# A change to a kernel

A Trainium2 kernel in raw Bass. Each change is traced through the code before it is run; then its result is given, and at the end why.

## The inputs

From the reference program:

~~~python
kernel_name = 'mk_xattn_seq_d2_seqx_r2_98df86'
~~~

The reference program's inputs, by name, type and shape:

~~~text
x: float32 [16, 256, 512]
ctx_1024: float32 [16, 256, 512]
mask_BxSxS2_bk0: bool [16, 256, 256]
L0_xattn_qn_w: float32 [512]
L0_xattn_qn_b: float32 [512]
L0_xattn_cn_w: float32 [512]
L0_xattn_cn_b: float32 [512]
L0_xattn_n2_w: float32 [512]
L0_xattn_n2_b: float32 [512]
L0_xattn_q_w: float32 [512, 512]
L0_xattn_kv_w: float32 [512, 1024]
L0_xattn_proj_w: float32 [512, 512]
L0_xattn_proj_b: float32 [512]
L0_xattn_fc1_w: float32 [512, 2048]
L0_xattn_fc1_b: float32 [2048]
L0_xattn_fc2_w: float32 [2048, 512]
L0_xattn_fc2_b: float32 [512]
L1_xattn_Wq1: float32 [16, 512, 32]
L1_xattn_Wk1: float32 [16, 512, 32]
L1_xattn_Wv1: float32 [16, 512, 32]
L1_xattn_Wq2: float32 [16, 512, 32]
L1_xattn_Wk2: float32 [16, 512, 32]
L1_xattn_Wv2: float32 [16, 512, 32]
L1_xattn_ln1_g: float32 [512]
L1_xattn_ln1_b: float32 [512]
L1_xattn_ln2_g: float32 [512]
L1_xattn_ln2_b: float32 [512]
L1_xattn_ln3_g: float32 [512]
L1_xattn_ln3_b: float32 [512]
L1_xattn_fc1_w: float32 [512, 512]
L1_xattn_fc1_b: float32 [512]
L1_xattn_fc2_w: float32 [512, 512]
L1_xattn_fc2_b: float32 [512]
~~~

## The kernel

This version passes the check below. Parts that the changes do not touch are left out, as marked.

~~~python
import math
from contextlib import ExitStack
import numpy as np
import concourse.bass as bass
from concourse import mybir
F32 = mybir.dt.float32
F32R = mybir.dt.float32r
# ... lines 8 to 13 stand in the diff
P = 128
B, S, C = 16, 256, 512
H = 16
DH = C // H
KC = C // P
HC = P // DH
TT = S // P
HID = 4 * C
EPS = 1e-5
SCALE = float(DH) ** -0.5
# ... lines 24 to 29 stand in the diff
QUADS = P // QUAD
MLP_NT = 4
MLP_TURNS = B * S // (MLP_NT * P)
class Chain:
# ... lines 34 to 46 left out
    def hold(self, s):
        hold(self.eng, self.sem, self.base + self.k, s)
# ... lines 49 to 56 left out
def hold(eng, sem, value, s):
    eng.wait_ge(sem, value)
    eng.sem_inc(s["held"], 1)
# ... lines 60 to 67 left out
        self.nc.clear_and_free_semaphores(list(self.values()))
BASE = 16512
KB = 1024
# ... lines 71 to 77 stand in the diff
        assert self.end <= ROOM_END
    def __call__(self, name, shape, dt=F32):
        t = self.nc.alloc_sbuf_tensor_at(f"{self.kind}_{name}", shape, dt, offset=BASE + self.at)
        self.at += (math.prod(shape[1:]) * SIZE[dt] + 31) // 32 * 32
        assert self.at <= self.end, (self.kind, name)
        return t
class Common:
    def __init__(self, nc):
# ... lines 86 to 88 left out
        self.key = r("key", [P, S])
        self.iota = r("iota", [P, S], I32)
        self.own_head = r("own_head", [P, P])
# ... lines 92 to 97 stand in the diff
        return [ctx.enter_context(nc.psum_tensor(f"{kind}_{name}", [P, 512], F32)) for name in names]
OPENING, OPENED, ROOM = "opening", "opened", "room"
def side_by_side(phase, following):
    opened = following is None
    for word in phase:
        if word == ROOM and not opened:
            opened = next(following) == OPENED
# ... lines 105 to 110 stand in the diff
        for n, (a, c) in enumerate(PASSES):
            last = pe.matmul(out, lhs(k, a), rhs(k, c), start=(k == 0 and n == 0),
                             stop=(k == KC - 1 and n == len(PASSES) - 1))
    return last
def attention_phase(nc, kind, x_src, ctx_src, mask_src, dst, mats, vecs, common, last):
    masked_ctx, causal, cross = kind == "mask", kind == "causal", kind == "cross"
    lengths = not masked_ctx
    two = not causal
    NP = 4 if two else 2
# ... lines 120 to 131 left out
    def room(start, size):
        return Room(nc, kind, start, size)
# ... lines 134 to 138 left out
    if masked_ctx:
# ... lines 140 to 145 left out
        r = room(REST + 60 * KB, 12 * KB)
        quads = [r(f"{n}_by_quads", [P, TT * 4, P]) for n in ("x", "c")]
        t32.insert(0, r("x_turned", [P, 2, 2, S]))
        r = room(4 * SLOT, SLOT)
# ... lines 150 to 162 stand in the diff
        rs32 = r("rs32", [P, TT, 2 * HC, DH])
        wcol = r("wcol", [P, 4, KC])
        wraw = r("wraw", [P, 4, QUADS])
        sums = r("sums", [P, KC // 2, TT, 2 * HC])
        low = r("low", [P, 4, TT])
        rs = r("rs", [P, TT, 2 * HC])
        stats = r("stats", [P, 4, 6])
        mv = r("mv", [P, 4, 2])
# ... lines 171 to 177 stand in the diff
        prob = rest("prob", [P, 4, TT, S])
        x_in = rest("x_in", [P, TT, C])
        z = rest("z", [P, TT, C])
        res = rest("res", [P, TT, C])
        r = room(3 * SLOT, SLOT)
        QK = r("qk_parts", [P, 2, 4, S], F32R)
        V = r("v", [P, TT, H, DH])
        OT = [r("ot0", [P, S])]
        sums = r("sums", [P, KC // 2, TT, 2 * HC])
        low = r("low", [P, 4, TT])
# ... lines 188 to 207 left out
    if causal:
# ... lines 209 to 213 left out
        raw = [room(REST + at * KB, 8 * KB)(f"raw{i}", [P, KC, C])[:] for i, at in enumerate((44, 52, 36))]
    if cross:
# ... lines 216 to 228 left out
        stage = r("stage", [P, KC, C])
        raw = [stage[:]] + [r(f"raw{i}", [P, KC, C])[:] for i in (1, 2)]
# ... lines 231 to 240 left out
    where = dict(zip(
        {"mask": ("SC0", "SC1", "SC2", "SC3", "PT", "O", "W0", "W1"),
         "causal": ("SC0", "SC1", "W1", "O", "SC2", "SC3", "W0", "PT"),
         "cross": ("SC0", "SC1", "W0", "O", "SC2", "SC3", "W1", "PT")}[kind],
        banks(nc, kind, {
            "mask": ("scores0", "scores1", "scores2", "scores3", "probsT", "attended", "work0", "work1"),
# ... lines 247 to 252 stand in the diff
    def t_bank(b, k):
        if cross and isinstance(b, int) and b == 0:
# ... lines 255 to 266 left out
    POST_BANK = (W1, O) if cross else (SC[2], O)
    def shared(b):
        return isinstance(b, int) and (masked_ctx and b == B - 1 or cross and b == 0)
    def probs_bank(b, u):
# ... lines 271 to 276 stand in the diff
        if masked_ctx:
            return [(wraw[:, i, :], v) for i, v in enumerate(vecs[0:4])]
# ... lines 279 to 284 left out
    WIDTH = (P, S) if causal else (S, S)
    FROM = (0, P) if causal else (0, S)
    def sync(sp):
# ... lines 288 to 304 left out
        def rows_by_quads(b):
            if not isinstance(b, int) or b > 2:
                hold(sp, s["t_ps"], NP * (b - 1) + 2, s)
            for t in range(TT):
                at = x_src[bass.ds(b, 1), t * P:(t + 1) * P]
# ... lines 310 to 313 left out
        def rows_to_see(b):
            hold(sp, s["x_seen"], b, s)
            if isinstance(b, int) and b <= 2:
                sp.wait_ge(s["t_ps"], NP * b)
# ... lines 318 to 343 left out
        def store(b):
            hold(sp, s["out_ready"], b + 1, s)
            sp.dma_start(tokens(dst, b), (res if masked_ctx else y)[:]).then_inc(stored, IT)
        def load_matrix(i):
            if i >= 3 and cross:
                sp.wait_ge(s["w_lo_done"], KC * (i - 2))
            sp.dma_start(raw[i], (spread_rows if spread(i) else rows)(mats[i])).then_inc(s[f"stage_loaded{i}"], IT)
# ... lines 351 to 367 left out
        if causal:
            sp.wait_ge(last["t_lo"], KC * MLP_TURNS)
# ... lines 370 to 372 left out
            sp.wait_ge(last["x_biased"], MLP_NT * MLP_TURNS)
            sp.wait_ge(last["xn_ready"], MLP_NT * MLP_TURNS)
            load_matrix(2)
            sp.wait_ge(last["f2_step"], (HID // P - 1) * (MLP_TURNS - 1) + 4)
            load_vecs()
            yield OPENED
            sp.wait_ge(common.s["mlp_stored"], IT * MLP_TURNS)
# ... lines 380 to 402 left out
        def turn(b, prev=True, nxt=True, after=True, late=True):
            ending = cross and not nxt
            if ending and b == B - 1:
                sp.wait_ge(s["t_ps"], NP * B)
# ... lines 407 to 439 left out
        yield from turn(0, prev=False, late=False)
        yield from turn(1, late=False)
# ... lines 442 to 448 left out
        yield from turn(B, nxt=False, after=False)
# ... lines 450 to 455 left out
    def gpsimd(pool):
        def constants():
# ... lines 458 to 462 left out
            pool.affine_select(out=by_head, in_=by_head, compare_op=ALU.is_ge, fill=0.0, base=0,
                               pattern=[[-DH, HC], [0, DH]], channel_multiplier=1).then_inc(s["head_chain"], 1)
            pool.wait_ge(s["head_chain"], 2)
            pool.affine_select(out=by_head, in_=by_head, compare_op=ALU.is_ge, fill=0.0, base=DH - 1,
                               pattern=[[DH, HC], [0, DH]], channel_multiplier=-1).then_inc(s["head_chain"], 1)
# ... lines 468 to 476 left out
        if causal:
            pool.wait_ge(last["f2_step"], (HID // P - 1) * (MLP_TURNS - 1) + 4)
# ... lines 479 to 493 left out
        def gain(b, k):
            hold(pool, s["t_ps"], NP * b + k + 1, s)
            at = 2 * (k // 2)
            for i in range(2):
                ch = 2 * (k % 2) + i
                ins = pool.tensor_scalar(t32[k // 2][:, k % 2, i, :], t32[k // 2][:, k % 2, i, :],
                                         wcol[:, at, ch:ch + 1], wcol[:, at + 1, ch:ch + 1], ALU.mult, ALU.add)
            ins.then_inc(s["t_act"], 1)
        def turned_hi(b, k):
            if k % 2 == 0 and not (isinstance(b, int) and b == 0):
                pool.wait_ge(*((s["qk_ps"], KC * b) if k else (s["x_left"], b)))
# ... lines 505 to 510 stand in the diff
                pool.tensor_tensor(res[:, t], res[:, t], p_bias[:], ALU.add).then_inc(s["res_biased"], 1)
            pool.wait_ge(s["res_biased"], TT * b)
        def matrix_hi(i):
            pool.wait_ge(s[f"stage_loaded{i}"], IT)
            for k in range(KC):
                pool.tensor_copy(W[i][:, 0, k], raw[i][:, k]).then_inc(s["w_hi_done"], 1)
# ... lines 517 to 545 left out
        def last_norm(b):
# ... lines 547 to 550 left out
            for t in range(TT):
                ins = pool.tensor_scalar(y[:, t], (y if cross else res)[:, t], minus_mean[i][:, t:t + 1],
                                         rstd[i][:, t:t + 1], ALU.add, ALU.mult)
                ins.then_inc(s["normed"], 1)
            pool.wait_ge(s["normed"], TT * b)
            if causal:
                pool.sem_inc(s["res_free"], 1)
        def last_gain(b):
            gain, shift = (g3, b3) if cross else (g_rep, b_rep)
            for t in range(TT):
                pool.tensor_tensor(y[:, t], y[:, t], gain[:], ALU.mult).then_inc(s["gained"], 1)
# ... lines 562 to 566 left out
        def turn(b, prev=True, cur=True, nxt=True):
            if masked_ctx:
                if nxt:
                    normalise(b + 1)
                elif cur:
# ... lines 572 to 592 stand in the diff
                    query0(b, 1)
                    query0(b, 2)
# ... lines 595 to 637 left out
        if masked_ctx:
# ... lines 639 to 646 left out
            for t in range(TT):
                pool.tensor_scalar(c_in[:, t], c_in[:, t], minus_mean[:, TT + t:TT + t + 1],
                                   rstd[:, TT + t:TT + t + 1], ALU.add, ALU.mult).then_inc(s["x_ready"], 2)
# ... lines 650 to 672 left out
        yield from turn(0, prev=False)
# ... lines 674 to 681 left out
        yield from turn(B, cur=False, nxt=False)
# ... lines 683 to 685 left out
    def scalar(act):
# ... lines 687 to 691 left out
        def turned(b, k):
            act.wait_ge(s["t_ps"], NP * b + k + 1)
            if masked_ctx:
                at = 2 * (k // 2)
                for i in range(2):
                    ch = 2 * (k % 2) + i
                    ins = act.activation(t32[k // 2][:, k % 2, i, :], turned_rows(b, k)[:, i], ACT.Identity,
                                         scale=wcol[:, at, ch:ch + 1], bias=wcol[:, at + 1, ch:ch + 1])
                ins.then_inc(s["t_act"], 1)
                return
            if causal and k == 1 and (not isinstance(b, int) or b > 0):
                act.wait_ge(s["v_ps"], 2 * b)
            to = (xT if k < 2 else cT)[0][:, 2 * (k % 2):2 * (k % 2) + 2, :]
            act.activation(to, turned_rows(b, k), ACT.Copy).then_inc(s["t_hi"], 1)
        def qk(b, c):
# ... lines 707 to 715 left out
        def values(b, t):
            act.wait_ge(s["v_ps"], 2 * b + t + 1)
            if t == 0 and (not isinstance(b, int) or b > 0):
                act.wait_ge(s["av_done"], KC * b)
# ... lines 720 to 740 stand in the diff
        def attended(b, c, n=1):
            act.wait_ge(s["av_done"], KC * b + c + n)
            act.wait_ge(s["nan_done"], KC * b + c + n)
            for i in range(n):
                at = S * ((c + i) % 2)
                act.activation(OT[(c + i) % 2][:], O[:, at:at + S], ACT.Identity,
                               bias=nan0[:, (c + i) % KC:(c + i) % KC + 1]).then_inc(s["ot_done"], 1)
        def post_hi(b, p):
            if cross:
                act.wait_ge(s["post_ps"], 2 * (b - 1) + p + 1)
                for i in range(2):
                    ch = 2 * p + i
                    ins = act.activation(x2T[0][:, ch, :], POST_BANK[p][:, i * S:(i + 1) * S], ACT.Identity,
                                         scale=gb_col[:, 0, ch:ch + 1])
# ... lines 755 to 765 left out
        def relu(b, p):
            act.wait_ge(s["f1_ps"], 2 * (b - 1) + p + 1)
            act.wait_ge(s["bias_done"], 1)
            for i in range(2):
                m = 2 * p + i
                ins = act.activation(h32[:, m, :], (W0 if p else W1)[:, i * S:(i + 1) * S], ACT.Relu,
                                     bias=f1c[:, m:m + 1])
            ins.then_inc(s["f1_act"], 1)
        def mask_turn(b, prev, cur, nxt):
# ... lines 775 to 778 left out
            if prev:
                pair_kept(b, -1)
            if cur and prev:
                exps(b, 2)
# ... lines 783 to 791 stand in the diff
                post_hi(b, 1)
# ... lines 793 to 836 stand in the diff
            post_hi(b + 1, 0)
            if not nxt:
# ... lines 839 to 1039 left out
        if masked_ctx:
            act.wait_ge(s["first_rstd"], 2)
            for t in range(TT):
                act.activation(x_in[:, t], x_in[:, t], ACT.Identity, scale=rstd[:, t:t + 1],
                               bias=first_bias[:, t:t + 1]).then_inc(s["first_ready"], 1)
# ... lines 1045 to 1103 left out
    def vector(dve):
# ... lines 1105 to 1113 left out
        def turn_over(b, k):
            if masked_ctx:
                if k % 2 == 0:
                    dve.wait_ge(s[f"quads_loaded{k // 2}"], LOADS * b)
                dve.wait_ge(s["t_lo"], NP * (b - 1) + k + 1)
# ... lines 1119 to 1122 left out
            if cross:
# ... lines 1124 to 1128 left out
                dve.wait_ge(s["t_lo"], NP * (b - 1) + k + 1)
# ... lines 1130 to 1141 left out
            if isinstance(b, int) and b == 0:
                dve.wait_ge(last["t_act"], KC * MLP_TURNS)
            elif not isinstance(b, int) or b > 1:
                dve.wait_ge(s["t_lo"], NP * (b - 1) + k + 1)
# ... lines 1146 to 1148 left out
        def front(b):
            dve.wait_ge(s["x_loaded"], IT * (b + 1))
            if masked_ctx and isinstance(b, int) and b == 0:
                for i, sem in enumerate((s["first_var"], s["var_ready"])):
# ... lines 1153 to 1164 left out
                    dve.tensor_scalar(rstd[:, both], mv[:, both, 1], EPS, None, ALU.add).then_inc(sem, 1)
            elif masked_ctx:
# ... lines 1167 to 1176 left out
                dve.tensor_scalar(rstd[:], mv[:, :, 1], EPS, None, ALU.add).then_inc(s["var_ready"], 1)
# ... lines 1178 to 1183 left out
        def turned(b, k):
            dst_t = (xT if k < 2 else cT)
            sl = slice(2 * (k % 2), 2 * (k % 2) + 2)
            if masked_ctx:
                dve.wait_ge(s["t_hi"], NP * b + k + 1)
                dve.tensor_tensor(dst_t[1][:, sl, :], t32[k // 2][:, k % 2], dst_t[0][:, sl, :].bitcast(F32),
                                  ALU.subtract).then_inc(s["t_lo"], 1)
                return
            dve.wait_ge(s["t_hi"], NP * b + k + 1)
            dve.tensor_tensor(dst_t[1][:, sl, :], turned_rows(b, k), dst_t[0][:, sl, :].bitcast(F32), ALU.subtract
                              ).then_inc(s["t_lo"], 1)
        def qk_lo(b, c):
# ... lines 1196 to 1198 left out
            dve.tensor_tensor(QK[:, r, 0:4:3, :], G[:].rearrange("p (a s) -> p a s", a=2),
                              QK[:, r, 1:3, :].bitcast(F32), ALU.subtract).then_inc(s["qk_lo"], 1)
# ... lines 1201 to 1212 left out
        def mask_floats(b):
            dve.wait_ge(s["m_loaded"], IT * (b + 1))
            if not isinstance(b, int) or b > 0:
                dve.wait_ge(s["masked"], UNITS * b)
            dve.tensor_scalar(mask[:], m_in[:], F32_MAX, None, ALU.mult).then_inc(s["m_ready"], 1)
# ... lines 1218 to 1223 stand in the diff
                dve.wait_ge(s["m_ready"], b + 1)
            if h == 0 and not cross:
                hold(dve, s["s_ready"], KC * b + c + 1, s)
# ... lines 1227 to 1230 left out
            else:
                for qt in range(TT):
                    at = slice(FROM[qt], FROM[qt] + WIDTH[qt])
# ... lines 1234 to 1236 left out
            ins.then_inc(s["masked"], 1)
        def over_sums(b, p):
            dve.wait_ge(s["exp_done"], UNITS * b + 2 * HC * (p + 1))
            chain.done(dve.reciprocal(rs[:], sums[:, p]))
            chain.wait()
            dve.tensor_copy(rs32[:], rs[:].unsqueeze(3).to_broadcast([P, TT, 2 * HC, DH])).then_inc(s["rs_done"], 1)
        def normed(b, p):
            dve.wait_ge(s["z_ps"], 2 * b + p + 1)
            at = 2 * (p % 2)
            dve.tensor_tensor(z32[:, at:at + 2, :], OT[:].rearrange("p (c s) -> p c s", c=2),
                              O[:].rearrange("p (c s) -> p c s", c=2), ALU.mult).then_inc(s["z_done"], 2)
        def attended(b, c, n=1):
            dve.wait_ge(s["z_ps"], KC * b + c + n)
            c = c % KC
            some, at = slice(HC * (c % 2), HC * (c % 2 + n)), S * (c % 2)
# ... lines 1252 to 1256 left out
            dve.tensor_tensor(z[:, :, c * P:(c + n) * P].rearrange("p t (h d) -> p t h d", h=HC * n),
                              O[:, at:at + n * S].rearrange("p (t h d) -> p t h d", t=TT, h=HC * n),
                              own.unsqueeze(3).to_broadcast([P, TT, HC * n, DH]), ALU.mult).then_inc(s["z_done"], n)
        def ln_var(b, i):
# ... lines 1261 to 1265 left out
            dve.tensor_scalar(rstd[i][:], mv[:, :, 1], EPS, None, ALU.add).then_inc(s["lnvar"], 1)
# ... lines 1267 to 1272 left out
        def values(b, t):
            dve.wait_ge(s["v_ps"], 2 * b + t + 1)
            dve.tensor_copy(V[:, t], V_BANK[:].rearrange("p (h d) -> p h d", d=DH)).then_inc(s["v_ready"], 1)
# ... lines 1276 to 1286 left out
        def shift_through():
            dve.wait_ge(s["bias_ps"], 1)
            dve.tensor_tensor(f1c[:], W1[:, 0:KC], f1b[:], ALU.add).then_inc(s["bias_done"], 1)
# ... lines 1290 to 1314 left out
        def project(b, t):
# ... lines 1316 to 1318 left out
            dve.tensor_tensor(res[:, t], project_bank(b, t)[:], res[:, t], ALU.add).then_inc(s["proj_read"], 1)
# ... lines 1320 to 1329 left out
        def fed(b, t):
# ... lines 1331 to 1334 left out
            dve.tensor_tensor(y[:, t], W0[:], f2b[:], ALU.add).then_inc(s["proj_read"], 1)
# ... lines 1336 to 1348 left out
        def mask_turn(b, prev, cur, nxt, after=True):
# ... lines 1350 to 1385 left out
            if not nxt:
                yield ROOM
# ... lines 1388 to 1394 stand in the diff
            elif nxt:
                turn_over(b + 1, 3)
# ... lines 1397 to 1401 left out
                project(b, 1)
            minima(b, 3)
# ... lines 1404 to 1409 stand in the diff
            over_sums(b, 1)
            if not prev:
# ... lines 1412 to 1634 left out
        def last_shift():
            for t in range(TT):
                at = (B - 1) * TT + t
# ... lines 1638 to 1650 left out
        def cross_end(b):
# ... lines 1652 to 1714 left out
            for t in range(TT):
                dve.wait_ge(s["tail_rstd"], t + 1)
                dve.scalar_tensor_tensor(out=c_in[:, t], in0=c_in[:, t], scalar=rstd[1][:, t:t + 1], in1=b3[:],
                                         op0=ALU.mult, op1=ALU.add).then_inc(s["tail_ready"], 1)
        def turn(b, prev=True, cur=True, nxt=True, after=True):
# ... lines 1720 to 1806 left out
        yield from turn(0, prev=False)
# ... lines 1808 to 1817 left out
        yield from turn(B, cur=False, nxt=False)
        if cross:
            dve.sem_inc(common.s["past_cross"], 1)
    def tensor(pe):
# ... lines 1822 to 1864 left out
        def scores(b, c):
            n = KC * b + c + 1
            r = c % 2
            pe.wait_ge(s["qk_lo"], n)
            if lengths:
# ... lines 1870 to 1876 stand in the diff
                    for h in range(HC):
                        own = slice(h * DH, (h + 1) * DH)
                        ins = pe.matmul(SC[h][:, at], QK[own, r, 1 - a, qt * P:(qt + 1) * P],
                                        QK[own, r, 2 + p, 0:WIDTH[qt]], start=(m == 0),
# ... lines 1881 to 1887 left out
        def turn_probs(b, u):
            n = UNITS * b + u + 1
            h = u % HC
            pe.wait_ge(s["exp_done"], n)
# ... lines 1892 to 1898 stand in the diff
                    if kt * P < WIDTH[qt]:
                        ins = pe.transpose(probs_bank(b, u)[:, at:at + P], prob[:, u % 4, qt, kt * P:(kt + 1) * P],
                                           ident[:])
                        at += P
            ins.then_inc(s["pt_ready"], 1)
        def probs_free(b, c):
            turned_free(b, c)
# ... lines 1906 to 1917 stand in the diff
                for kt in range(TT):
# ... lines 1919 to 1927 stand in the diff
                for qt in range(TT):
                    at = S * (c % 2) + (n * qt + i) * P
                    ins = pe.transpose(O[:, at:at + P], OT[(c + i) % 2][:, qt * P:(qt + 1) * P], ident[:])
            ins.then_inc(s["z_ps"], n)
        def turn_sums(b, p):
            pe.wait_ge(s["rs_done"], 2 * b + p + 1)
            pe.wait_ge(s["ot_done"], 2 * b + p + 1)
            for i in range(2):
                for qt in range(TT):
                    ins = pe.transpose(O[:, i * S + qt * P:i * S + (qt + 1) * P],
                                       rs32[:, qt, HC * i:HC * (i + 1)].rearrange("p h d -> p (h d)"), ident[:])
            ins.then_inc(s["z_ps"], 1)
# ... lines 1940 to 2008 left out
        def scores_taken(b, u):
            pe.wait_ge(s["exp_done"], UNITS * b + u + 1)
# ... lines 2011 to 2020 left out
        def mask_turn(b, prev, cur, nxt):
            if prev:
                scores(b, 0)
                attend(b, -2, 2)
# ... lines 2025 to 2038 stand in the diff
            keys(b, 2)
            turn_probs(b, 4)
            turn_probs(b, 5)
            if prev:
                pe.wait_ge(s["post_lo"], 2 * b)
                pe.wait_ge(s["v_ready"], 2 * b + 2)
# ... lines 2045 to 2051 left out
            else:
                values(b, 1, 1)
            turn_probs(b, 7)
# ... lines 2055 to 2068 stand in the diff
            if prev:
                pe.wait_ge(s["proj_read"], TT * (b - 1) + 2)
# ... lines 2071 to 2077 stand in the diff
            if not nxt:
                project(b, 1, 1)
            if nxt and prev:
                pe.wait_ge(s["qk_lo"], KC * (b + 1))
                pe.wait_ge(s["t_lo"], NP * (b + 1) + 2)
                queries(b + 1, 0)
                pe.wait_ge(s["t_lo"], NP * (b + 2))
                keys(b + 1, 0)
            elif nxt:
                pe.wait_ge(s["qk_lo"], KC * (b + 1))
                pe.wait_ge(s["t_lo"], NP * (b + 1) + 2)
# ... lines 2089 to 2091 left out
            if nxt and not prev:
                pe.wait_ge(s["t_lo"], NP * (b + 2))
                keys(b + 1, 0)
            if nxt:
                if prev:
                    pe.wait_ge(s["proj_read"], TT * b + 1)
                else:
                    pe.wait_ge(s["v_ready"], 2 * b + 2)
# ... lines 2100 to 2106 left out
        def causal_turn(b, prev, cur, nxt):
# ... lines 2108 to 2135 left out
            pe.wait_ge(s["v_ready"], 2 * b + 1)
# ... lines 2137 to 2160 left out
            if nxt:
                pe.wait_ge(s["t_lo"], NP * (b + 1) + 1)
# ... lines 2163 to 2165 left out
            if nxt:
                pe.wait_ge(s["t_lo"], NP * (b + 2))
# ... lines 2168 to 2351 left out
        def first_keys():
            first_product(QK_BANK[:, S:2 * S], 1, lambda k, a: W[1][:, a, k, 0:P], lambda k, p: cT[p][:, k, :],
                          NP - 2).then_inc(s["qk_ps"], 1)
# ... lines 2355 to 2383 left out
        if causal:
            yield OPENING
            pe.wait_ge(last["gelu"], HID // P * MLP_TURNS)
# ... lines 2387 to 2394 left out
        if cross:
            pe.wait_ge(last["v_ready"], 2 * B)
# ... lines 2397 to 2418 left out
            pe.wait_ge(last["copied"], UNITS * (B - 1) + 12)
# ... lines 2420 to 2425 left out
            pe.wait_ge(last["exp_done"], UNITS * B)
            pe.wait_ge(last["copied"], UNITS * B - 1)
# ... lines 2428 to 2434 left out
            pe.wait_ge(last["copied"], UNITS * B)
# ... lines 2436 to 2454 left out
def mlp_phase(nc, x_src, dst, normed, w1, w2, n_w, n_b, b1, b2, common, last):
    NT, TURNS = MLP_NT, MLP_TURNS
    N = NT * P
    MH = HID // P
    x_t = x_src.rearrange("b s c -> (b s) c").rearrange("(n t p) c -> n p t c", t=NT, p=P)
    d_t = dst.rearrange("b s c -> (b s) c").rearrange("(n t p) c -> n p t c", t=NT, p=P)
# ... lines 2461 to 2471 stand in the diff
    b2r = r("b2r", [P, C])
    ncol = r("ncol", [P, 2, KC])
    b1col = r("b1col", [P, MH])
    stats = r("stats", [P, NT, 6])
# ... lines 2476 to 2493 left out
    def sync(sp):
        def load_piece(i):
            if i >= 2:
                sp.wait_ge(s["w_lo"], i - 1)
            sp.dma_start(stage[:, i % 2], pieces[i]).then_inc(s[f"stage_loaded{i % 2}"], IT)
        def normed_rows(b):
            hold(sp, s["xn_ready"], NT * (b + 1), s)
            sp.dma_start(n_t[bass.ds(b, 1)].rearrange("o p t c -> p (o t) c"), xn[:]).then_inc(s["xn_kept"], IT)
# ... lines 2502 to 2526 left out
        def turn(b, last=False):
# ... lines 2528 to 2542 left out
    def gpsimd(pool):
# ... lines 2544 to 2546 left out
        def residual(b, first=False):
# ... lines 2548 to 2550 left out
            for t in range(NT):
                pool.tensor_tensor(y[:, t], x[:, t], b2r[:], ALU.add).then_inc(s["x_biased"], 1)
# ... lines 2553 to 2566 left out
    def scalar(act):
        def matrix_hi(i, quarters=range(4)):
            act.wait_ge(s[f"stage_loaded{i % 2}"], IT * (i // 2 + 1))
            for k in quarters:
                act.activation(part_of(0, i)[:, k, :], stage[:, i % 2, k, :], ACT.Copy).then_inc(s["w_hi"], 1)
        def turned(b, k):
# ... lines 2573 to 2575 left out
            act.activation(xT32[:, k % 2, :], TB[k % 2][:], ACT.Identity, scale=ncol[:, 0, k:k + 1],
                           bias=ncol[:, 1, k:k + 1]).then_inc(s["t_act"], 1)
        def gelu(b, m):
            act.wait_ge(s["f1_ps"], MH * b + m + 1)
            act.activation(h32[:, m % 2, :], F1[m % 2][:], ACT.Gelu, bias=b1col[:, m:m + 1]).then_inc(s["gelu"], 1)
# ... lines 2581 to 2630 left out
    def vector(dve):
        dve.sem_inc(s["acc_read"], 1)
        def norm(b):
# ... lines 2634 to 2642 left out
            dve.tensor_scalar(rstd[:], mv[:, :, 1], EPS, None, ALU.add).then_inc(s["var_ready"], 1)
        def apply(b):
            dve.wait_ge(s["rstd_ready"], b + 1)
            if not isinstance(b, int) or b > 1:
# ... lines 2647 to 2652 stand in the diff
        def matrix_lo(i, quarters=range(4)):
            dve.wait_ge(s["w_hi"], 4 * i + quarters[-1] + 1)
            for k in quarters:
                ins = dve.tensor_tensor(part_of(1, i)[:, k, :], stage[:, i % 2, k, :],
# ... lines 2657 to 2678 left out
        def finish(b):
            dve.wait_ge(s["x_biased"], NT * (b + 1))
            for t in range(NT):
                dve.wait_ge(s["acc_ready"], NT * b + t + 1)
                ins = dve.tensor_tensor(y[:, t], ACC[t][:], y[:, t], ALU.add)
                ins.then_inc(s["acc_read"], 1)
            dve.wait_ge(s["acc_read"], NT * (b + 1) + 1)
# ... lines 2686 to 2745 left out
    def tensor(pe):
        def turn_over(k):
            if k == 0:
                pe.wait_ge(s["xn_ready"], NT)
# ... lines 2750 to 2765 left out
        def down(b, m, first=False):
            pe.wait_ge(s["h_lo"], MH * b + m + 1)
            if first and m % 4 == 0:
                pe.wait_ge(s["w_lo"], m // 2 + 2)
# ... lines 2770 to 2776 stand in the diff
                    pe.wait_ge(s["acc_read"], NT * b + t + 1 if t == 0 else NT * b + 1)
                for n, (a, p) in enumerate(PASSES):
# ... lines 2779 to 2812 left out
        yield from turn(0, first=True)
# ... lines 2814 to 2818 left out
def two_layers(nc, a, out):
# ... lines 2820 to 2823 left out
    common = Common(nc)
# ... lines 2825 to 2828 left out
    normed = nc.dram_tensor("normed_rows", [B, S, C], F32).ap()
# ... lines 2830 to 2891 left out
~~~

## The check

Each version is built for the chip and then run in the instruction-level simulator with its race detector on. The run must end, and the outputs must be finite and agree with the reference within bounds. A version can fail by a data race, a semaphore race, a deadlock, NaN or inf, wrong values, a read of memory that it has not written, or a refusal by the build. The simulator fills memory that was never written with NaN and refuses most reads of bytes that still belong to an earlier tile.

## Change 1, to the kernel above

~~~diff
--- before.py
+++ after.py
@@ -8,6 +8,7 @@
 BF16 = mybir.dt.bfloat16
 I32 = mybir.dt.int32
 U8 = mybir.dt.uint8
+F16 = mybir.dt.float16
 ALU = mybir.AluOpType
 ACT = mybir.ActivationFunctionType
 AX_X = mybir.AxisListType.X
@@ -24,6 +25,8 @@
 F32_MAX = float(np.finfo(np.float32).max)
 CUT = 2.0 ** 127
 TRI = 1e38
+LIFT = 10.0
+PARTS16 = ((0, 0), (0, 1), (0, 2), (1, 0), (1, 1))
 UNITS = KC * TT * 2
 IT = 16
 QUAD = 32
@@ -71,7 +74,7 @@
 SLOT = 16 * KB
 REST = 8 * SLOT
 ROOM_END = 212832
-SIZE = {F32: 4, F32R: 4, I32: 4, U8: 1}
+SIZE = {F32: 4, F32R: 4, I32: 4, U8: 1, F16: 2, BF16: 2}
 class Room:
     def __init__(self, nc, kind, start, size):
         self.nc, self.kind, self.at, self.end = nc, kind, start, start + size
@@ -92,6 +95,7 @@
         self.ones = r("ones", [P, P], F32R)
         self.keep = r("rows_that_count", [P, B * TT])
         self.largest = r("rows_largest", [P, B * TT])
+        self.v_low = r("values_low", [P, TT, 2, P], BF16)
         self.s = Signals(nc, "all")
 def banks(nc, kind, names):
     with ExitStack() as ctx:
@@ -105,6 +109,8 @@
     while not opened:
         opened = next(following) == OPENED
 PASSES = ((0, 0), (0, 1), (1, 0))
+def turned_by_pe(kind):
+    return KC // 2 * HC if kind == "mask" else UNITS
 def product(pe, out, lhs, rhs, half=None):
     last = None
     for k in range(KC) if half is None else range(KC // 2 * half, KC // 2 * (half + 1)):
@@ -150,13 +156,21 @@
         prob = r("prob", [P, 4, TT, S])
         V = r("v", [P, TT, H, DH])
         z32 = r("z32", [P, KC, S])
-        probT = room(5 * SLOT, SLOT)("probT", [P, 8, 512])
+        r = room(5 * SLOT, SLOT)
+        probT = r("probT", [P, 4, 512])
+        PT16 = r("probT_parts", [P, 2, 2, 2, TT, TT, P], F16)
+        prob_even = room(REST + 36 * KB, 8 * KB)("prob_even", [P, 4, TT, S])
+        prob_end = room(REST + 60 * KB, 8 * KB)("prob_end", [P, 4, TT, S])
+        raw_of = [room(at, 8 * KB)(f"raw{i}", [P, KC, C])[:]
+                  for i, at in enumerate((5 * SLOT, 5 * SLOT + 8 * KB, 4 * SLOT, REST + 44 * KB))]
         r = room(6 * SLOT, SLOT)
         zT = [r(f"zT_{part}", [P, KC, S], F32R) for part in ("hi", "lo")]
         res = r("res", [P, TT, C])
         p_bias = r("p_bias", [P, C])
+        VP = [r(f"v_part{i}", [P, TT, 2, P], BF16) for i in range(2)] + [common.v_low]
+        V_EVEN = V[:].rearrange("p t (g i h) d -> p t g i (h d)", g=2, i=2)[:, :, :, 0]
         r = room(7 * SLOT, SLOT)
-        stage = r("stage", [P, KC, C])
+        P16 = r("prob_parts", [P, 2, 2, 2, TT * S], F16)
         mask = r("mask", [P, TT, S])
         m_in = r("m_in", [P, TT, S], U8)
         OT = r("ot", [P, 2 * S])
@@ -171,7 +185,8 @@
         minus_mean = r("minus_mean", [P, 4])
         rstd = r("rstd", [P, 4])
         first_bias = r("first_bias", [P, TT])
-        raw = [probT[:, 0:4, :], probT[:, 4:8, :], prob[:].rearrange("p u t s -> p u (t s)"), stage[:]]
+        lifted = r("lifted", [P, 4, TT])
+        raw = raw_of
     else:
         xT = [rest(f"xT_{part}", [P, KC, S], F32R) for part in ("hi", "lo")]
         probT = rest("probT", [P, 8, 512])
@@ -247,6 +262,7 @@
             "causal": ("scores0", "scores1", "work1", "attended", "scores2", "scores3", "work0", "probsT"),
             "cross": ("scores0", "scores1", "work0", "attended", "scores2", "scores3", "work1", "probsT")}[kind])))
     SC = [where[f"SC{i}"] for i in range(HC)]
+    RING = 4 if masked_ctx else 8
     PT, O, W0, W1 = where["PT"], where["O"], where["W0"], where["W1"]
     HALF = C // 2
     T_BANK = (W1, O) if causal else (SC[2], SC[3], SC[2], SC[3])
@@ -271,6 +287,14 @@
         h = u % HC
         return PT if h == 3 or h == 2 and shared(b) else SC[h]
     END_BANK = (W0, PT, SC[2], SC[3])
+    def crossed(c):
+        return masked_ctx and c % 2 == 0
+    def turned_before(b, c):
+        return turned_by_pe(kind) * b + HC * (c // 2 if masked_ctx else c)
+    def probs(b, c):
+        if crossed(c):
+            return prob_end if isinstance(b, int) and b == B - 1 else prob_even
+        return prob
     s = Signals(nc, kind)
     stored = common.s[f"{kind}_stored"]
     def where_vecs():
@@ -505,6 +529,16 @@
             hold(pool, s["t_act"], NP * b + k + 1, s)
             pool.tensor_copy((cT if k // 2 else xT)[0][:, 2 * (k % 2):2 * (k % 2) + 2, :], t32[k // 2][:, k % 2]
                              ).then_inc(s["t_hi"], 1)
+        def low_halves(b, c, i):
+            pool.wait_ge(s["p_high"], 4 * b + c + i + 1)
+            pool.tensor_tensor(P16[:, i, 1], probs(b, c)[:, 2 * i:2 * i + 2].rearrange("p u t s -> p u (t s)"),
+                               P16[:, i, 0], ALU.subtract).then_inc(s["p_low"], 1)
+        def values_left(b):
+            pool.wait_ge(s["v_high"], b + 1)
+            pool.tensor_tensor(V_EVEN, V_EVEN, VP[0][:], ALU.subtract).then_inc(s["v_left"], 1)
+        def values_low(b):
+            pool.wait_ge(s["v_middle"], b + 1)
+            pool.tensor_tensor(VP[2][:], V_EVEN, VP[1][:], ALU.subtract).then_inc(s["v_low"], 1)
         def add_bias(b):
             pool.wait_ge(s["res_loaded"], IT * b)
             for t in range(TT):
@@ -572,21 +606,28 @@
                     yield ROOM
                 if prev:
                     add_bias(b)
-                if nxt and not prev:
-                    for k in range(NP):
-                        gain(b + 1, k)
-                        turned_hi(b + 1, k)
-                elif nxt:
+                if not cur:
+                    yield ROOM
+                    return
+                low_halves(b, 0, 0)
+                low_halves(b, 0, 1)
+                values_left(b)
+                if nxt:
                     gain(b + 1, 0)
                     gain(b + 1, 1)
+                    if not prev:
+                        values_low(b)
                     gain(b + 1, 2)
+                if prev or not nxt:
+                    values_low(b)
+                if nxt:
                     turned_hi(b + 1, 0)
                     turned_hi(b + 1, 1)
                     gain(b + 1, 3)
                     turned_hi(b + 1, 2)
                     turned_hi(b + 1, 3)
-                if not cur:
-                    yield ROOM
+                low_halves(b, 2, 0)
+                low_halves(b, 2, 1)
                 return
             if causal:
                 if cur:
@@ -720,21 +761,42 @@
             act.activation(V[:, t], V_BANK[:].rearrange("p (h d) -> p h d", d=DH), ACT.Copy
                            ).then_inc(s["v_ready"], 1)
         def exps(b, u):
-            act.wait_ge(s["masked"], UNITS * b + u + 1)
             c, h = u // HC, u % HC
+            if crossed(c):
+                act.wait_ge(s["lifted"], UNITS // 2 * b + HC * (c // 2) + h + 1)
+            else:
+                act.wait_ge(s["masked"], UNITS * b + u + 1)
             for qt in range(TT):
                 w = WIDTH[qt]
-                ins = act.activation(prob[:, u % 4, qt, 0:w], SC[h][:, FROM[qt]:FROM[qt] + w], ACT.Exp,
-                                     bias=low[:, u % 4, qt:qt + 1], scale=-1.0,
+                ins = act.activation(probs(b, c)[:, u % 4, qt, 0:w], SC[h][:, FROM[qt]:FROM[qt] + w], ACT.Exp,
+                                     bias=(lifted if crossed(c) else low)[:, u % 4, qt:qt + 1], scale=-1.0,
                                      accum_out=sums[:, c // 2, qt, HC * (c % 2) + h:HC * (c % 2) + h + 1])
             ins.then_inc(s["exp_done"], 1)
         def copy(b, u):
             c = u // HC
-            act.wait_ge(s["pt_ready"], UNITS * b + u + 1)
+            act.wait_ge(s["pt_ready"], turned_before(b, c) + u % HC + 1)
             if u % HC == 0 and (c >= 2 or not isinstance(b, int) or b > 0):
                 act.wait_ge(s["av_done"], KC * b + c - 1)
             n = sum(WIDTH)
-            act.activation(probT[:, u % 8, 0:n], probs_bank(b, u)[:, 0:n], ACT.Copy).then_inc(s["copied"], 1)
+            act.activation(probT[:, u % RING, 0:n], probs_bank(b, u)[:, 0:n], ACT.Copy).then_inc(s["copied"], 1)
+        def high_halves(b, c, i):
+            if i == 0 and (c >= 2 or not isinstance(b, int) or b > 0):
+                act.wait_ge(s["probs_turned"], 2 * IT * (2 * b + c // 2))
+            act.wait_ge(s["exp_done"], UNITS * b + HC * c + 2 * i + 2)
+            act.activation(P16[:, i, 0], probs(b, c)[:, 2 * i:2 * i + 2].rearrange("p u t s -> p u (t s)"), ACT.Copy
+                           ).then_inc(s["p_high"], 1)
+        def cross_over(b, c, i):
+            act.wait_ge(s["p_low"], 4 * b + c + i + 1)
+            if i == 0 and (c >= 2 or not isinstance(b, int) or b > 0):
+                act.wait_ge(s["av_done"], KC * b + c - 1)
+            act.dma_start_transpose(PT16[:, i].rearrange("p a u q k s -> p (a u q k) s"),
+                                    P16[:, i].rearrange("p a u n -> p (a u n)")).then_inc(s["probs_turned"], IT)
+        def values_high(b):
+            act.wait_ge(s["v_ready"], 2 * b + 2)
+            act.activation(VP[0][:], V_EVEN, ACT.Copy).then_inc(s["v_high"], 1)
+        def values_middle(b):
+            act.wait_ge(s["v_left"], b + 1)
+            act.activation(VP[1][:], V_EVEN, ACT.Copy).then_inc(s["v_middle"], 1)
         def pair_kept(b, p):
             act.wait_ge(s["av_done"], KC * b + 2 * p + 2)
             act.activation(OT[:], O[:], ACT.Copy).then_inc(s["ot_done"], 1)
@@ -783,9 +845,8 @@
                 exps(b, 3)
                 qk(b, 1)
             if cur:
-                copy(b, 0)
-                copy(b, 1)
-                copy(b, 2)
+                high_halves(b, 0, 0)
+                high_halves(b, 0, 1)
             if not cur:
                 yield ROOM
             if prev:
@@ -793,44 +854,53 @@
             if not cur:
                 yield ROOM
                 return
-            copy(b, 3)
             if prev:
                 values(b, 1)
+                values_high(b)
             if not nxt:
                 yield ROOM
-            for u in (4, 5, 6):
-                exps(b, u)
+            exps(b, 4)
+            exps(b, 5)
+            cross_over(b, 0, 0)
+            exps(b, 6)
             exps(b, 7)
             qk(b, 2)
+            cross_over(b, 0, 1)
             copy(b, 4)
             copy(b, 5)
             copy(b, 6)
+            if prev:
+                values_middle(b)
             if not nxt:
                 yield ROOM
                 yield ROOM
             copy(b, 7)
             if not prev:
                 values(b, 1)
+                values_high(b)
             if not nxt:
                 yield ROOM
             for u in (8, 9, 10):
                 exps(b, u)
-            pair_kept(b, 0)
             exps(b, 11)
             qk(b, 3)
-            copy(b, 8)
-            copy(b, 9)
-            copy(b, 10)
+            if not prev:
+                values_middle(b)
+            high_halves(b, 2, 0)
+            high_halves(b, 2, 1)
+            pair_kept(b, 0)
             if not nxt:
                 yield ROOM
-            copy(b, 11)
-            for u in (12, 13, 14):
-                exps(b, u)
+            exps(b, 12)
+            exps(b, 13)
+            cross_over(b, 2, 0)
+            exps(b, 14)
             exps(b, 15)
             if not prev:
                 matrix_hi(3)
             if nxt:
                 qk(b + 1, 0)
+            cross_over(b, 2, 1)
             copy(b, 12)
             copy(b, 13)
             copy(b, 14)
@@ -1218,6 +1288,13 @@
         def minima(b, c, heads=range(HC)):
             for h in heads:
                 masks_and_minima(b, HC * c + h)
+                if crossed(c) and h > 0:
+                    lift(b, c, h - 1)
+            if crossed(c):
+                lift(b, c, HC - 1)
+        def lift(b, c, h):
+            dve.wait_ge(s["masked"], UNITS * b + HC * c + h + 1)
+            dve.tensor_scalar(lifted[:, h, :], low[:, h, :], LIFT, None, ALU.add).then_inc(s["lifted"], 1)
         def masks_and_minima(b, u):
             c, h = u // HC, u % HC
             if masked_ctx and u == 0:
@@ -1388,7 +1465,6 @@
             qk_lo(b, 3)
             if not prev:
                 turn_over(b + 1, 2)
-            normed(b, 0)
             if nxt and prev:
                 for k in range(NP):
                     turned(b + 1, k)
@@ -1404,6 +1480,7 @@
             if not nxt:
                 yield ROOM
                 project(b, 1)
+            normed(b, 0)
             if nxt and not prev:
                 turned(b + 1, 2)
                 turned(b + 1, 3)
@@ -1870,7 +1947,9 @@
                 pe.wait_ge(s["cut_ready"], n)
             if c > 0 or not isinstance(b, int) or b > 0:
                 pe.wait_ge(s["exp_done"], UNITS * b + HC * c)
-                pe.wait_ge(s["copied"], UNITS * b + HC * c - 1)
+                last_is_apart = 0 if crossed(c - 1) else 1
+                if not (isinstance(b, int) and turned_before(b, c) == 0):
+                    pe.wait_ge(s["copied"], turned_before(b, c) - last_is_apart)
             for qt in range(TT):
                 at = slice(FROM[qt], FROM[qt] + WIDTH[qt])
                 for m, (a, p) in enumerate(PASSES):
@@ -1892,7 +1971,7 @@
             if h == (2 if u >= 0 and shared(b) else 3):
                 probs_free(b, u // HC)
             if h == 3 and (cross and u < 0 or shared(b)):
-                pe.wait_ge(s["copied"], n - 1)
+                pe.wait_ge(s["copied"], turned_before(b, u // HC) + h)
             at = 0
             for kt in range(TT):
                 for qt in range(TT):
@@ -1906,12 +1985,15 @@
             if lengths and not (isinstance(b, int) and KC * b + c + 1 >= KC * B):
                 pe.wait_ge(s["len_ready"], KC * b + c + 2)
         def turned_free(b, c):
-            if c > 0 or not isinstance(b, int) or b > 0:
-                pe.wait_ge(s["copied"], UNITS * b + HC * c)
+            if not (isinstance(b, int) and turned_before(b, c) == 0):
+                pe.wait_ge(s["copied"], turned_before(b, c))
         def attend(b, c, n=1):
             pe.wait_ge(s["z_done"], KC * b + c + 1)
             for c in range(c, c + n):
-                pe.wait_ge(s["copied"], UNITS * b + HC * (c + 1))
+                if crossed(c):
+                    attend_parts(b, c)
+                    continue
+                pe.wait_ge(s["copied"], turned_before(b, c + 1))
                 if c == 0:
                     pe.wait_ge(s["v_ready"], 2 * b + 2)
                 at = S * (c % 2)
@@ -1919,9 +2001,22 @@
                     q0 = P if causal and kt else 0
                     for h in range(HC):
                         ins = pe.matmul(O[h * DH:(h + 1) * DH, at + q0:at + S], V[:, kt, HC * (c % KC) + h, :],
-                                        probT[:, (HC * c + h) % 8, kt * S:kt * S + S - q0],
+                                        probT[:, (HC * c + h) % RING, kt * S:kt * S + S - q0],
                                         start=(kt == 0), stop=(kt == 1))
                 ins.then_inc(s["av_done"], 1)
+        def attend_parts(b, c):
+            pe.wait_ge(s["probs_turned"], 2 * IT * (2 * b + c // 2 + 1))
+            if c == 0:
+                pe.wait_ge(s["v_low"], b + 1)
+            at = S * (c % 2)
+            for kt in range(TT):
+                for n, (a, v) in enumerate(PARTS16):
+                    for h in range(HC):
+                        ins = pe.matmul(O[h * DH:(h + 1) * DH, at:at + S],
+                                        VP[v][:, kt, c % KC // 2, h * DH:(h + 1) * DH],
+                                        PT16[:, h // 2, a, h % 2, :, kt, :],
+                                        start=(kt == 0 and n == 0), stop=(kt == 1 and n == len(PARTS16) - 1))
+            ins.then_inc(s["av_done"], 1)
         def attended(b, c, n=1):
             pe.wait_ge(s["ot_done"], KC * b + c + n)
             for i in range(n):
@@ -2025,14 +2120,9 @@
                 pe.wait_ge(s["qk_lo"], KC * b + 1)
                 queries(b, 1)
                 keys(b, 1)
-            turn_probs(b, 0)
-            turn_probs(b, 1)
-            if prev:
                 turn_sums(b, -1)
-            turn_probs(b, 2)
             pe.wait_ge(s["v_ready"], 2 * b + 1)
             values(b, 1, None if prev else 0)
-            turn_probs(b, 3)
             scores(b, 1)
             pe.wait_ge(s["qk_lo"], KC * b + 2)
             queries(b, 2)
@@ -2055,14 +2145,10 @@
             if not nxt:
                 yield ROOM
             scores(b, 2)
-            attend(b, 0, 2)
             pe.wait_ge(s["qk_lo"], KC * b + 3)
             queries(b, 3).then_inc(s["x_left"], 1)
             keys(b, 3)
-            turn_probs(b, 8)
-            turn_probs(b, 9)
-            turn_sums(b, 0)
-            turn_probs(b, 10)
+            attend(b, 0, 2)
             if not nxt:
                 scores_taken(b, 11)
                 yield ROOM
@@ -2071,7 +2157,7 @@
                 project(b, 1, 0)
                 if nxt:
                     project(b, 1, 1)
-            turn_probs(b, 11)
+            turn_sums(b, 0)
             if not nxt:
                 yield ROOM
             scores(b, 3)
@@ -2461,11 +2547,11 @@
     n_t = normed.rearrange("b s c -> (b s) c").rearrange("(n t p) c -> n p t c", t=NT, p=P)
     n_q = normed.rearrange("b s c -> (b s) c").rearrange("(n r) c -> n r c", r=N)
     r = Room(nc, "mlp", REST, 75 * KB)
-    xn = r("xn", [P, NT, C])
+    x = r("x", [P, NT, C])
     xT = [r(f"xT_{part}", [P, KC, N], F32R) for part in ("hi", "lo")]
     hT = [r(f"hT_{part}", [P, 2, N], F32R) for part in ("hi", "lo")]
     xT32 = r("xT", [P, 2, N])
-    x = r("x", [P, NT, C])
+    xn = r("xn", [P, NT, C])
     stage = r("stage", [P, 2, 4, 512])
     y = common.mlp_rows = r("y", [P, NT, C])
     h32 = r("h32", [P, 2, N])
@@ -2647,6 +2733,8 @@
                 dve.wait_ge(s["xn_kept"], IT * (b - 1))
             elif b == 1:
                 dve.wait_ge(s["t_ps"], KC)
+            else:
+                dve.wait_ge(last["p_low"], 4 * (B - 1))
             for t in range(NT):
                 dve.tensor_scalar(xn[:, t], x[:, t], mv[:, t, 0:1], rstd[:, t:t + 1], ALU.subtract, ALU.mult
                                   ).then_inc(s["xn_ready"], 1)
@@ -2770,7 +2858,7 @@
             for t in range(NT):
                 if first and m == 0:
                     if t == 0:
-                        pe.wait_ge(last["copied"], HC * KC * B)
+                        pe.wait_ge(last["copied"], turned_by_pe("mask") * B)
                     elif t == 1:
                         pe.wait_ge(last["z_done"], KC * B + 1)
                 if m == 0:
~~~

### Trace

1. The hunks, in order.
 - Constants: F16, LIFT = 10, PARTS16, and sizes for F16 and BF16.
 - Common: a new 1 KiB `v_low`.
 - `turned_by_pe`: 8 units per batch for mask, 16 otherwise.
 - Mask memory: `probT` falls to 4 units beside `PT16`; `prob_even`, `prob_end`, `raw_of`, `VP`, `P16` and `lifted` appear; `stage` goes.
 - RING, `crossed`, `turned_before` and `probs` are added.
 - Pool: `low_halves`, `values_left`, `values_low`, in a new order.
 - Act: `exps`, `copy`, `high_halves`, `cross_over` and the value splits.
 - DVE: `lift`; `normed(b, 0)` moves later.
 - PE: waits on `copied`, `attend_parts`, a new order.
 - MLP: `x` and `xn` swap places, a wait on `p_low` is added, and the `copied` target changes.

2. Space. `probT` is 4·512·4 = 8192 bytes. `PT16` holds 4096 two-byte elements, 8192 bytes, so slot 5 is exactly 16 KiB. Slot 6: zT 8192, res 4096, p_bias 2048 and two VP of 1024 make 16384, exact. Slot 7: P16 8192, mask 2048, m_in 512, OT 2048 and rs32 2048 make 14848. The small tiles (64+64+128+32+64+96+32+32+32+32+32 = 608) bring it to 15456, which fits. Common: REST + 75 KiB is 207872, leaving 4960 to ROOM_END if it starts there. The visible tiles are 1024+1024+512+512+128+128 = 3328, and v_low makes 4352, leaving 608. Lines 86 to 88 are left out; one 512-byte tile there still fits, so the total cannot be closed fully.

3. REST overlaps. `prob_even` is at 36 to 44 KiB, raw 3 at 44 to 52, and `prob_end` at 60 to 68, over the two quads tiles. Does `prob_end` destroy quads still wanted? It is written only for b = 15. Its exps depend on scores that need all chunks of xT and cT, which come after the last quads read. No batch 16 follows. That closes.

4. MLP layout: x 0–8, xT 8–24, hT 24–32, xT32 32–36, xn 36–44, stage 44–60, y 60–68. xn falls on `prob_even`. The wait is `last["p_low"], 4 * (B - 1)` = 60. Each batch adds four p_low, and batch 15 uses `prob_end`, so the last read of `prob_even` is number 60. Act's high read precedes the matching low. This closes. The x load at REST, y over `prob_end`, and weights over slot 7 depend on opening lines that are left out.

5. Split counts. `high_halves` gives p_high 4b+1, 4b+2 for c=0 and 4b+3, 4b+4 for c=2; `low_halves` waits for `4 * b + c + i + 1`, the same. May exps(b, 8) overwrite `prob_even` while Pool reads c=0? Act passes `cross_over(b, 0, 1)` first, which waits for p_low 4b+2. Exps for the next batch follow `cross_over(b, 2, 1)`. Closed.

6. DMA transpose. Each `cross_over` adds 16, so a batch adds 64. `attend_parts` waits for 32(2b+c/2+1): 32, then 64 for b=0; for attend(1, -2) it is 64. Could one count be reached by another DMA's early increments? `high_halves` waits for 32(2b+c/2) before P16 is rewritten, so only two transposes are in flight and the full 32 is demanded. The Trainium skill on DMA warns of shared semaphores, and of transposing streams on two queues; here both come from ACT, one stream. PT16 reuse waits for av_done 4b+c-1: for c=2, 4b+1, the c=0 attend. Right.

7. Transposed layout. Input per i is 2048 columns as (a, u, qt, kt, 128). The output block j has key on the partition and query along it. `PT16[:, h // 2, a, h % 2, :, kt, :]` reads 2·128 queries, matching 256 output columns. The start bytes are multiples of 32.

8. Values. V_EVEN takes i=0 of (g i h): groups 0 and 2. VP0 = bf16(V); V becomes the remainder; VP1; VP2. Readers of the old VP ended once `values` waits av_done at KC·b. Act, Pool, Act, Pool are chained by v_high, v_left, v_middle, v_low. Odd c=1 reads V after c=0's v_low wait, which covers v_ready.

9. Turned counts. Only units 4–7 and 12–15 are transposed on PE. turned_before(b,1) = 8b, (b,2) = 8b+4, (b,3) = 8b+4. scores(b,2) waits copied 8b+3, since one unit is in PT; scores(b,3) waits 8b+4; scores(b,0) 8b-1; scores(0,1) skips and is held by exp_done 4. Ring: copy c=3 waits av_done 4b+2, when c=1 is consumed. For b=15, h=3 of c=1: 8b+3, the h=2 copy. Causal and cross return the old numbers. MLP waits 8·16 = 128, the true total.

10. Deadlock. In turn 0, Act's `values_middle` waits v_left behind Pool's c=0 lows; Pool then does gain 0, 1 and values_low before gain 2. PE issues keys(b,3) before attend(b,0,2), so Act's qk(3) does not wait on it. `pair_kept(b,0)` waits av_done 4b+2, then turn_sums waits ot_done, then scores(3), then minima(3), then `normed(b,0)`. The next attend needs z_done 4b+3, after normed. In middle turns DVE's turned needs Pool's turned_hi, which needs v_low and keys(3), both earlier. No cycle appears.

11. Lift. `lifted` counts 8b+4(c/2)+h+1 and lift follows its own `masked` wait, so Act sees SC too. Reuse at c=2 is behind s_ready, behind exp_done 16b+8. e^10 is 22026, below the fp16 maximum; sums use the same bias, so the factor cancels. A huge low absorbs the 10. Five products leave an error near 2^-22.

12. Legality. Pool touches only SBUF. Narrow types never go to PSUM from Act or DVE. The Trainium skill's PSUM page lets a group start per bank and quadrant; four heads use four quadrants, and c=0 ends before c=1 starts.

13. Counts, order and layouts agree. The riskiest new access is Act's rewrite of P16 under the transpose, closed by the `probs_turned` wait. The remaining doubt lies in the MLP's unseen early writes into slot 7 and REST. The forecast is a pass, with a data race as the likeliest alternative.

Verdict before the run: it passes the check (chance of passing: 66 in 100).

### Result

The version failed with a data race.

~~~text
RaceCondition: Single-core race (core 0)
WRITE(causal_xT_hi_133) without proper synchronization with prior op READ(mlp_x_106) which is Pool instruction #443, but this WRITE is only synchronized with Pool instructions through #442.
Prior Instruction I-5413 :  PL TensorTensor wait:S[mlp_y_seen]>=R[Pool_tmp_5407] out=[dt.float32@mlp_y_114_set:[[2048, 128], [1, 512]]] in=[dt.float32@mlp_x_106_set:[[2048, 128], [1, 512]], dt.float32@mlp_b2r_116_set:[[512, 128], [1, 512]]] op=AluOpType.add  update:S[mlp_x_biased]++1
Current Instruction I-1237 : ACT Activation wait:S[causal_t_ps]>=1 out=[dt.float32r@causal_xT_hi_133_set:[[1024, 128], [1, 512]]] in=[dt.float32@causal_work1_set:[[512, 128], [1, 512]], 0, 1, 0] func=ActivationFunctionType.Copy  update:S[causal_t_hi]++1
~~~

## Trying a fix

The message sets Act's write of `causal_xT_hi` (I-1237, wait `causal_t_ps` >= 1) against Pool's read of `mlp_x` (I-5413, Pool #443); the write is ordered only behind Pool #442. The swap hunk, `x = r("x", [P, NT, C])` first in the room, set it off: `x` now occupies REST 0 to 8 KiB, where causal's `xT` parts likely start, while before `xn` did. Pool's residual add still reads `x` late, and nothing in Act's `turned(0, 0)` waits for it. Only sync waits for `x_biased`, before `load_matrix(2)` at 36 KiB. A repair can order the first write behind all MLP_NT * MLP_TURNS = 32 adds. Act is the right place: DVE's `xT_lo` writes follow through `t_hi`. Swapping back would put the early-loaded `x` over `prob_even`.

~~~diff
--- before.py
+++ after.py
@@ -741,4 +741,6 @@
                 ins.then_inc(s["t_act"], 1)
                 return
+            if causal and k == 0 and isinstance(b, int) and b == 0:
+                act.wait_ge(last["x_biased"], MLP_NT * MLP_TURNS)
             if causal and k == 1 and (not isinstance(b, int) or b > 0):
                 act.wait_ge(s["v_ps"], 2 * b)
~~~

The count 32 is the total that sync already awaits, so all Pool reads of `x` precede Act's first `xT_hi` write and, through `t_hi`, DVE's `xT_lo`. The last residual add waits for the previous turn's store and, as the message shows, for `mlp_y_seen`; no cycle is expected. `raw2` now overlies `xn`; its `t_lo` wait likely covers the last `xn_kept` transfer. The remaining risk is a later race in left-out lines or the numerical bounds. A pass is more likely than not. Chance of passing: 76 in 100.

The patched version passed the check.

The pass confirms that waiting for the 32 adds cures the race; the patched version was not run on a chip. "Only sync waits for `x_biased`" is false: DVE's `finish` has `dve.wait_ge(s["x_biased"], NT * (b + 1))`. What the forecast says of the last add's needs, and of the last `xn_kept` transfer, rests partly on left-out lines.

## Why change 1 failed

Bytes passed on to a new phase on another engine need a wait, or a chain of waits, from their last old reader to their first new writer; the race message shows this order missing between Pool's read and Act's write. Before the change `xn` lay there, its reads already behind the DVE wait `last["t_act"]`, and `x` was guarded at its own address by SP. The Trainium skill's overview calls unsynchronised access by independent engines a real hazard, so a chip can read overwritten residual rows.

The trace in hindsight. Step 4 stopped short. It placed `x 0–8` and `xn 36–44`, but tested the move only against the mask phase before the MLP, such as `prob_even`, and not against the phase after it. Step 13's claim that the layouts agree was therefore false, and its doubt named only the MLP's own early writes.

Three printed places pointed to the fault. Causal `xT` is taken from `rest`. Its `turned` gives Act only `act.wait_ge(s["t_ps"], NP * b + k + 1)` for b = 0, k = 0. SP's `sp.wait_ge(last["x_biased"], MLP_NT * MLP_TURNS)` stands before `load_matrix(2)`, whose raw buffer is at REST + 36 KiB, the old place of `x`. That wait stayed with the old address. The count of 60 in step 4 and the turned counts of step 9 hold, but neither bears on the causal side of the swap.

To carry over. When two tiles swap addresses, check both the phase before and the phase after: for each old reader or writer of the moved tile, find a wait, or a chain of waits, that orders it before the next write of those bytes, since a wait on another queue may guard only the old address.
